# A change to a kernel

A Trainium2 kernel in raw Bass. Each change is traced through the code before it is run; then its result is given, and at the end why.

## The inputs

From the reference program:

~~~python
kernel_name = 'mk_lm_tower_d2_tok_ids1024_r4_20c446'
~~~

The reference program's inputs, by name, type and shape:

~~~text
x: int32 [16, 128]
L0_tok_weight: float32 [50257, 256]
L0_attn_Wqkv: float32 [768, 256]
L0_attn_bqkv: float32 [768]
L0_attn_Wout: float32 [256, 256]
L0_attn_bout: float32 [256]
L0_attn_gamma: float32 [256]
L0_attn_beta: float32 [256]
L0_ffn_CB: float32 [256, 256]
L0_ffn_SCB: float32 [256]
L0_ffn_bias: float32 [256]
L1_attn_Wq: float32 [256, 256]
L1_attn_bq: float32 [256]
L1_attn_Wk: float32 [256, 256]
L1_attn_bk: float32 [256]
L1_attn_Wv: float32 [256, 256]
L1_attn_bv: float32 [256]
L1_attn_Wo: float32 [256, 256]
L1_attn_bo: float32 [256]
L1_attn_proj: float32 [64, 16]
L1_attn_W1: float32 [1024, 256]
L1_attn_b1: float32 [1024]
L1_attn_W2: float32 [256, 1024]
L1_attn_b2: float32 [256]
L1_attn_g2: float32 [256]
L1_attn_be2: float32 [256]
L1_attn_g3: float32 [256]
L1_attn_be3: float32 [256]
L1_ffn_router_w: float32 [8, 256]
L1_ffn_expert_gate: float32 [8, 256, 512]
L1_ffn_expert_up: float32 [8, 256, 512]
L1_ffn_expert_down: float32 [8, 512, 256]
L1_ffn_shared_gate: float32 [256, 512]
L1_ffn_shared_up: float32 [256, 512]
L1_ffn_shared_down: float32 [512, 256]
~~~

## The kernel

This version passes the check below. Parts that the changes do not touch are left out, as marked.

~~~python
from contextlib import ExitStack
import concourse.bass as bass
from concourse import mybir
ALU = mybir.AluOpType
ACT = mybir.ActivationFunctionType
AX = mybir.AxisListType
F32 = mybir.dt.float32
F16 = mybir.dt.float16
F32R = mybir.dt.float32r
U32 = mybir.dt.uint32
I32 = mybir.dt.int32
MAX = bass.bass_isa.ReduceOp.max
P = 128
MOE_SLOTS = 2
# ... lines 15 to 22 stand in the diff
ROWS = ["v0_bias", "out0_bias", "gamma0", "beta0", "ffn0_scb", "ffn0_bias",
        "v1_bias", "out1_bias", "g2", "be2", "b2", "g3", "be3"]
def bass_lm_tower(nc, idx, table, w_qk0, w_v0, w_out0, cb, w_qk1, w_v1, w_out1, proj, w_ff1, w_ff2,
                  w_router, w_shared_gate, w_shared_up, w_shared_down, w_experts, rows, cols, ident, causal,
                  head_sum, before, out):
    D = table.shape[1]
    T = idx.shape[1]
    KD = D // P
    HEADS, DH = 16, D // 16
    PAIRS = HEADS // 2
    M = proj.shape[1]
    FF1 = w_ff1.shape[2]
    KF = FF1 // P
    F = w_shared_gate.shape[2]
    KE = F // P
    E = w_router.shape[2]
    V1 = DH + 1
# ... lines 40 to 47 left out
    with ExitStack() as ctx:
        def sb(name, shape, dt=F32):
            return ctx.enter_context(nc.sbuf_tensor(name, shape, dt))
        def sem(name):
            return ctx.enter_context(nc.semaphore(name))
# ... lines 53 to 58 left out
        id_sb = sb("id_sb", [P, P])
# ... lines 60 to 63 left out
        ln_eps = sb("ln_eps", [P, 1])
        cols_sb = sb("cols_sb", [P, cols.shape[1]])
        spare = [RESIDENT * EXPERT, E * EXPERT]
        def overlaid(k, n):
            at = spare[0]
# ... lines 69 to 84 left out
        row = {n: rows_sb[:, i, :] for i, n in enumerate(ROWS)}
        at = [0]
        def columns(n):
            at[0] += n
            return cols_sb[:, at[0] - n:at[0]]
# ... lines 90 to 94 left out
        partition = columns(1)
        yA, tmpA, preA = sb("yA", [P, D]), sb("tmpA", [P, D]), sb("preA", [P, D])
        yTA = sb("yTA", [P, KD, P])
# ... lines 98 to 104 stand in the diff
        qkB = sb("qkB", [P, 4, P])
# ... lines 106 to 116 stand in the diff
        gC = sb("gC", [P, F])
        tC = sb("tC", [P, F])
        hT = sb("hT", [P, KE, P])
# ... lines 120 to 127 stand in the diff
        top = sb("top", [P, 4])
        psA = ctx.enter_context(nc.psum_tensor("psA", [P, 3, 512], F32))
        psB = ctx.enter_context(nc.psum_tensor("psB", [P, 3, 512], F32))
        psC = ctx.enter_context(nc.psum_tensor("psC", [P, 2, 512], F32))
# ... lines 132 to 141 left out
        flatS = S_sb[:].rearrange("p b a n -> p (b a n)")
        tile_expert = sb("tile_expert", [P, SORTED_TILES], I32)[:]
        tile_row = sb("tile_row", [P, SORTED_TILES], I32)[:]
        sorted_dram = nc.dram_tensor("sorted_rows", [(E * SPAN + 1) * P, ROW], F32, kind="Internal").ap()
        names = """idx_loaded small_loaded vectors_loaded zero_ready consts_ready gathered_rest
# ... lines 147 to 157 stand in the diff
        pad_tile_stored table_ready xT_psum xT_ready eg_psum eu_psum
        tanh_eg eh_ready ehT_psum ehT_ready ey_psum ey_ready eg_ready
        table_step prepared unused""".split()
# ... lines 161 to 168 stand in the diff
        x_loaded = [sem(f"x_loaded{s}") for s in range(MOE_SLOTS)]
        home_loaded = [sem(f"home_loaded{s}") for s in range(MOE_SLOTS)]
        home_stored = [sem(f"home_stored{s}") for s in range(MOE_SLOTS)]
        xm = [yA[:], yB[:]]
        xT = [yTA[:], yTB[:]]
        eg1 = [kf[:].rearrange("p h m -> p (h m)")[:, 0:F], qf[:].rearrange("p h m -> p (h m)")[:, 0:F]]
        eg2 = [kf[:].rearrange("p h m -> p (h m)")[:, F:2 * F], qf[:].rearrange("p h m -> p (h m)")[:, F:2 * F]]
        eh = [xA[:], sqB[:]]
        ehT = [qkA[:], qkB[:]]
        ey = [tmpA[:], tmpB[:]]
        banks_of = [[psA[:, 0, :], psA[:, 1, :], psA[:, 2, :], psC[:, 0, :]],
                    [psB[:, 0, :], psB[:, 1, :], psB[:, 2, :], psC[:, 1, :]]]
        def flat(v):
# ... lines 182 to 189 stand in the diff
            return v.unsqueeze(2).broadcast_to([P, HEADS, n])
        def run_steps(engine, order):
            def step(u, active):
                for p, stage in order:
                    if p in active:
                        stage(u - p)
# ... lines 196 to 206 left out
        def _(sp):
            sp.dma_start(idx_sb[:], idx).then_inc(S["idx_loaded"], 16)
            for dst, src in ((id_sb[:], ident), (cols_sb[:], cols)):
                sp.dma_start(dst, src).then_inc(S["small_loaded"], 16)
            for dst, src in ((qk0_sb, w_qk0), (v0_sb, w_v0)):
                sp.dma_start(dst, src).then_inc(S["qkv0_loaded"], 16)
# ... lines 213 to 217 left out
            for h in range(8):
                sp.dma_start(proj_sb[DH * h:DH * h + DH, M * h:M * h + M], proj).then_inc(S["proj_loaded"], 16)
            for dst, src in ((cb_sb, cb), (qk1_sb, w_qk1), (v1w_sb, w_v1), (hsum_sb[:], head_sum), (out1_sb, w_out1)):
                sp.dma_start(dst, src).then_inc(S["middle_loaded"], 16)
            for dst, src in ((ff1_sb, w_ff1), (ff2_sb, w_ff2), (router_sb[:], w_router), (sg_sb, w_shared_gate),
                             (su_sb, w_shared_up), (sd_sb, w_shared_down), (before_sb[:], before)):
                sp.dma_start(dst, src).then_inc(S["last_loaded"], 16)
            sp.wait_ge(S["pads_ready"], 2)
            sp.dma_start(sorted_dram[E * SPAN * P:, :], pads[:]).then_inc(S["pad_tile_stored"], 16)
            def load_experts(first, last, done):
                for e in range(first, last):
                    sp.dma_start(we[:, e * EXPERT:(e + 1) * EXPERT], w_experts[e]).then_inc(S[done], 16)
# ... lines 230 to 274 left out
        def _(pool):
            pool.memset(pow_half[:], -0.5).then_inc(S["zero_ready"], 1)
            pool.memset(ln_eps[:], LN_EPS).then_inc(S["zero_ready"], 1)
            pool.memset(proj_sb[:], 0.0).then_inc(S["zero_ready"], 1)
# ... lines 279 to 286 stand in the diff
                pool.indirect_dma_start(out=H[:, t, :], out_offset=None, in_=table,
                                        in_offset=bass.IndirectOffsetOnAxis(ap=idx_sb[:, t:t + 1], axis=0)
                                        ).then_inc(done, 16)
# ... lines 290 to 294 left out
            for t in range(GATHERED_ALONE):
                gather(t, gathered[t])
            pool.wait_ge(S["zero_ready"], 3)
# ... lines 298 to 305 stand in the diff
            def ahead_A(t):
                if isinstance(t, int):
                    pool.wait_ge(S["vectors_loaded"], 16)
# ... lines 309 to 312 left out
                pool.tensor_tensor(preA[:], H[:, t, :], row["beta0"], ALU.add).then_inc(S["preA_ready"], 1)
            def ahead_A2(t):
                pool.tensor_tensor(preA[:], H[:, t, :], row["ffn0_bias"], ALU.add).then_inc(S["preA2_ready"], 1)
            def ahead_B(t):
                pool.wait_ge(src_ready[3], t + 1)
                pool.tensor_tensor(preB[:], yB[:], row["out1_bias"], ALU.add).then_inc(S["preB_ready"], 1)
# ... lines 319 to 322 left out
            def ahead_C(t):
                pool.wait_ge(S["x1_ready"], t + 1)
                pool.tensor_tensor(preC[:], x1[:], row["b2"], ALU.add).then_inc(S["preC_ready"], 1)
                pool.tensor_tensor(H[:, t, :], H[:, t, :], row["be3"], ALU.add).then_inc(S["hC_ahead"], 1)
            def scatter(t):
                pool.wait_ge(S["slot_ready"], t * 2 + 2)
                pool.wait_ge(S["tile_done"], t + 1)
                pool.sem_inc(S["unused"], 1)
# ... lines 331 to 337 stand in the diff
                (A, inverse_deviation(1)), (A, inverse_deviation(2)), (A, ahead_A2), (B, inverse_deviation(4)),
                (C, scatter),
# ... lines 340 to 358 left out
        def _(act):
            def operand(k, dst, src):
                def stage(t):
                    act.wait_ge(srcT_psum[k], t + 1)
                    act.activation(flat(dst[:]), src[:, 0:D], ACT.Copy).then_inc(srcT_ready[k], 1)
                return stage
            def round_before(t):
                if isinstance(t, int) and t == 0:
                    act.wait_ge(S["last_loaded"], 16 * 7)
                    act.activation(before16[:], before_sb[:], ACT.Copy).then_inc(S["before_ready"], 1)
            def exp_min(t):
                act.wait_ge(S["xmin_ready"], t + 1)
                act.activation(qz[:].rearrange("p a b n -> p (a b n)"), qz[:].rearrange("p a b n -> p (a b n)"),
                               ACT.Exp).then_inc(S["exp_ready"], 1)
            def square(t):
                act.wait_ge(S["qk1_ready"], t + 1)
                act.activation(flat(sqB[:]), flat(qkB[:]), ACT.Square).then_inc(S["square_ready"], 1)
            def high_qk(t):
                act.wait_ge(S["qk1_ready"], t + 1)
                act.activation(flat(qkR[:, 0]), flat(qkB[:]), ACT.Copy).then_inc(S["qk_high"], 1)
            def high_proj(t):
                if isinstance(t, int) and t == 0:
                    act.wait_ge(S["proj_scaled"], 1)
                    act.activation(projR[:, 0], proj_sb[:], ACT.Copy).then_inc(S["proj_high"], 1)
            def read_xk(t):
                act.wait_ge(S["xk_psum"], t + 1)
                act.activation(flat(kf[:]), psB[:, 1:3, :].rearrange("p b n -> p (b n)"), ACT.Copy
                               ).then_inc(S["xk_read"], 1)
            def exp_q(t):
                act.wait_ge(S["qexp_in"], t + 1)
                act.activation(flat(qf[:]), flat(qf[:]), ACT.Exp).then_inc(S["qfeat_ready"], 1)
            def exp_k(t):
                act.wait_ge(S["kexp_in"], t + 1)
                act.activation(flat(kf[:]), flat(kf[:]), ACT.Exp).then_inc(S["kexp_out"], 1)
            def read_qT(t):
# ... lines 394 to 399 stand in the diff
                    for f in range(4 * half, 4 * half + 4):
                        act.activation(ffT[:, f, :], psC[:, 1 - half, f % 4 * P:f % 4 * P + P], ACT.Relu,
                                       bias=b1_col[:, f:f + 1]).then_inc(S["ff_ready"], 1)
                return stage
            def tanh_top(t):
                act.wait_ge(S["logit_read"], t + 1)
                act.activation(top[:, 1:2], top[:, 0:1], ACT.Tanh, scale=0.5).then_inc(S["tanh_top"], 1)
            def tanh_gate(t):
                act.wait_ge(S["gate_psum"], t + 1)
                act.activation(tC[:], psC[:, 0, :], ACT.Tanh, scale=0.5).then_inc(S["tanh_gate"], 1)
            act.wait_ge(S["small_loaded"], 16 * 2)
# ... lines 411 to 419 stand in the diff
                    act.wait_ge(S["xT_psum"], j + 1)
                    act.activation(flat(xT[s]), banks_of[s][0][:, 0:D], ACT.Copy).then_inc(S["xT_ready"], 1)
            def expert_tiles(i, following):
# ... lines 423 to 427 left out
                for s, j in tiles_of(i):
                    act.wait_ge(S["ehT_psum"], j + 1)
                    act.activation(flat(ehT[s]), banks_of[s][3], ACT.Copy).then_inc(S["ehT_ready"], 1)
# ... lines 431 to 436 left out
        def _(dve):
            links = [0, 0, 0]
            def link(p, t, ins):
                links[p] += 1
                ins.then_inc(dve_step[p], 1)
                dve.wait_ge(dve_step[p], t * LINKS[p] + links[p])
            def begins(p):
                assert links[p] in (0, LINKS[p]), (p, links)
                links[p] = 0
            def norm_stats(k, p, src, t):
                dve.sem_inc(S["unused"], 1)
                link(p, t, dve.bn_stats(stats[:, k], src))
                dve.sem_inc(S["unused"], 1)
                dve.bn_aggr(mv[:, k], stats[:, k]).then_inc(var_ready[k], 1)
# ... lines 451 to 465 stand in the diff
                    dve.wait_ge(gathered[t], 16)
                else:
                    dve.wait_ge(S["gathered_rest"], 16 * (T - GATHERED_ALONE))
                norm_stats(0, 0, H[:, t, :], t)
            def a_norm(t):
                normalise(yA[:], H[:, t, :], 0, t).then_inc(src_ready[0], 1)
            def a_qkv(t):
                dve.wait_ge(S["qk0_psum"], t + 1)
                link(0, t, dve.tensor_tensor(xA[:], by4(psA[:, 1, :]), chunk_bias(qk0_bias, 4), ALU.add))
# ... lines 475 to 481 stand in the diff
                                                    in1=qz[:].rearrange("p a b n -> p (a b) n"),
                                                    op0=ALU.max, op1=ALU.add))
                for a in range(2):
                    link(0, t, dve.tensor_scalar(qz[:, :, a, :], qkA[:, 0:KD, :], FEAT_EPS, parity[:, a:a + 1],
                                                 ALU.add, ALU.mult))
                dve.tensor_scalar(qkA[:, KD:4, :], qkA[:, KD:4, :], FEAT_EPS, None,
                                  ALU.add).then_inc(S["qk0_ready"], 1)
            def a_mask(t):
                for b in range(4):
                    dve.wait_ge(S["scores_psum"], t * 4 + (b + 1))
# ... lines 492 to 500 stand in the diff
                norm_stats(1, 0, tmpA[:], t)
            def a_residual(t):
                link(0, t, normalise(tmpA[:], tmpA[:], 1, t))
                link(0, t, dve.tensor_tensor(tmpA[:], tmpA[:], row["gamma0"], ALU.mult))
                dve.wait_ge(S["preA_ready"], t + 1)
                link(0, t, dve.tensor_tensor(H[:, t, :], tmpA[:], preA[:], ALU.add))
                norm_stats(2, 0, H[:, t, :], t)
            def a_norm2(t):
                normalise(yA[:], H[:, t, :], 2, t).then_inc(src_ready[2], 1)
            def a_ffn(t):
# ... lines 511 to 513 left out
                link(0, t, dve.tensor_tensor(H[:, t, :], tmpA[:], preA[:], ALU.add))
# ... lines 515 to 517 left out
            def b_norm(t):
                normalise(yB[:], H[:, t, :], 3, t).then_inc(src_ready[3], 1)
            def b_qkv(t):
                dve.wait_ge(S["qk1_psum"], t + 1)
# ... lines 522 to 528 stand in the diff
                                  ).then_inc(S["qk_split"], 1)
            def b_kmax(t):
                dve.wait_ge(S["diag_psum"], t + 1)
                dve.tensor_copy(flat(diag[:]), psB[:, 0, 0:2 * HEADS]).then_inc(S["diag_read"], 1)
                dve.wait_ge(S["xk_read"], t + 1)
                dve.tensor_reduce(kmax[:, 0, :], kf[:], AX.X, ALU.max).then_inc(S["kmax_ready"], 1)
            def b_q(t):
                xq = psB[:, 0:2, :].rearrange("p b (h m) -> p (b h) m", m=M)
                dve.wait_ge(S["xq_psum"], t + 1)
                link(1, t, dve.tensor_reduce(qmax[:, 0, :], xq, AX.X, ALU.max))
                link(1, t, dve.tensor_tensor(qmax[:, 1, :], qmax[:, 0, :], diag[:, 0, :], ALU.add))
                dve.tensor_tensor(qf[:], xq, by_head(qmax[:, 1, :], M), ALU.subtract).then_inc(S["qexp_in"], 1)
            def b_k(t):
                dve.wait_ge(S["kmax_all"], t + 1)
                link(1, t, dve.tensor_tensor(kmax[:, 2, :], kmax[:, 1, :], diag[:, 1, :], ALU.add))
                dve.tensor_tensor(kf[:], kf[:], by_head(kmax[:, 2, :], M), ALU.subtract).then_inc(S["kexp_in"], 1)
            def b_keps(t):
                dve.wait_ge(S["kexp_out"], t + 1)
# ... lines 547 to 559 stand in the diff
                link(1, t, dve.tensor_tensor(tmpB[:], psB[:, 1, 0:D], preB[:], ALU.add))
                norm_stats(4, 1, tmpB[:], t)
            def b_x(t):
                link(1, t, normalise(tmpB[:], tmpB[:], 4, t))
                link(1, t, dve.tensor_tensor(tmpB[:], tmpB[:], row["g2"], ALU.mult))
                dve.tensor_tensor(x1[:], tmpB[:], row["be2"], ALU.add).then_inc(S["x1_ready"], 1)
# ... lines 566 to 571 left out
            def c_residual(t):
# ... lines 573 to 577 left out
            def c_norm(t):
                normalise(yC[:], H[:, t, :], 6, t).then_inc(src_ready[6], 1)
            def c_logits(t):
# ... lines 581 to 584 left out
            def c_choose(t):
# ... lines 586 to 589 left out
            def c_slot(t):
# ... lines 591 to 599 left out
            def c_hidden(t):
                dve.wait_ge(S["tanh_top"], t + 1)
# ... lines 602 to 604 left out
                dve.wait_ge(S["tanh_gate"], t + 1)
                link(2, t, dve.scalar_tensor_tensor(out=gC[:], in0=tC[:], scalar=1.0, in1=psC[:, 0, :],
                                                    op0=ALU.add, op1=ALU.mult))
                dve.wait_ge(S["up_psum"], t + 1)
                dve.scalar_tensor_tensor(out=flat(hT[:]), in0=gC[:], scalar=0.5, in1=psC[:, 1, :],
                                         op0=ALU.mult, op1=ALU.mult).then_inc(S["hT_ready"], 1)
            def c_down(t):
                dve.wait_ge(S["down_psum"], t + 1)
                link(2, t, dve.tensor_tensor(send[:, D:2 * D], psC[:, 0, 0:D], H[:, t, :], ALU.add))
                dve.sem_inc(S["tile_done"], 1)
            def prepare(t):
# ... lines 616 to 622 stand in the diff
                    dve.wait_ge(S["prepared"], 3)
            def prepare_proj(t):
                if isinstance(t, int) and t == 0:
                    dve.wait_ge(S["proj_loaded"], 16 * 8)
                    dve.tensor_scalar(proj_sb[:], proj_sb[:], float(DH) ** -0.25, None,
                                      ALU.mult).then_inc(S["proj_scaled"], 1)
            def low_proj(t):
                if isinstance(t, int) and t == 0:
                    dve.wait_ge(S["proj_high"], 1)
                    dve.tensor_tensor(projR[:, 1], proj_sb[:], projR[:, 0].bitcast(F32), ALU.subtract
                                      ).then_inc(S["proj_split"], 1)
            dve.wait_ge(S["small_loaded"], 16 * 2)
# ... lines 635 to 643 stand in the diff
                steps[0] += 1
                ins.then_inc(S["table_step"], 1)
                dve.wait_ge(S["table_step"], steps[0])
            first_tile, need, behind = rt[:, 0:E], rt[:, E:2 * E], [rt[:, 2 * E:3 * E], rt[:, 3 * E:4 * E]]
            count, shift = rt[:, 4 * E:5 * E], rt[:, 5 * E:6 * E]
# ... lines 649 to 661 left out
            src, d = need, 1
            while d < E:
                dst = behind[0] if src is not behind[0] else behind[1]
                then(dve.tensor_copy(dst[:, 0:d], src[:, 0:d]))
                then(dve.tensor_tensor(dst[:, d:E], src[:, d:E], src[:, 0:E - d], ALU.add))
                src, d = dst, 2 * d
# ... lines 668 to 683 left out
            def expert_tiles(i):
                for s, j in tiles_of(i):
                    dve.wait_ge(S["tanh_eg"], j + 1)
                    dve.scalar_tensor_tensor(out=eg2[s], in0=eg1[s], scalar=1.0, in1=banks_of[s][1],
                                             op0=ALU.add, op1=ALU.mult).then_inc(S["eg_ready"], 1)
                    dve.wait_ge(S["eg_ready"], j + 1)
                    dve.wait_ge(S["eu_psum"], j + 1)
                    dve.scalar_tensor_tensor(out=flat(eh[s]), in0=eg2[s], scalar=0.5, in1=banks_of[s][2],
                                             op0=ALU.mult, op1=ALU.mult).then_inc(S["eh_ready"], 1)
# ... lines 693 to 701 left out
        def _(pe):
            def matmul(o, a, b, start, stop):
                return pe.matmul(o, a, b, start=start, stop=stop)
            def transposed(k, dst, src):
                def stage(t):
                    pe.wait_ge(S["x1_ready"] if k == 5 else src_ready[k], t + 1)
                    if k == 5:
                        pe.wait_ge(S["tile_done"], t)
                    for c in range(KD):
                        ins = pe.transpose(dst[:, c * P:(c + 1) * P], src[:, c * P:(c + 1) * P], id_sb[:])
                    ins.then_inc(srcT_psum[k], 1)
                return stage
            def by_token(o, a, b, chunks):
                for c in range(chunks):
                    ins = matmul(o, a[:, c, :], b[:, c, :], c == 0, c == chunks - 1)
                return ins
            def by_channel(bank, yT, w, blocks):
                for n, m in enumerate(blocks):
                    for c in range(KD):
                        ins = matmul(bank[:, n * P:(n + 1) * P], w[:, c, m * P:(m + 1) * P], yT[:, c, :],
                                     c == 0, c == KD - 1)
                return ins
            def a_qkv(t):
                pe.wait_ge(srcT_ready[0], t + 1)
                by_channel(psA[:, 1, :], yTA, qk0_sb, range(4)).then_inc(S["qk0_psum"], 1)
                by_token(psA[:, 2, 0:D], yTA, v0_sb, KD).then_inc(S["v0_psum"], 1)
            def a_scores(b):
# ... lines 729 to 735 stand in the diff
                    for half in range(2):
                        ins = matmul(psA[:, b % 3, half * 256:half * 256 + 256], qkA[rows_of, KD + half, :],
# ... lines 738 to 753 stand in the diff
            def a_ffn(t):
                pe.wait_ge(srcT_ready[2], t + 1)
                by_token(psA[:, 1, 0:D], yTA, cb_sb, KD).then_inc(S["ffn0_psum"], 1)
            def b_qkv(t):
                pe.wait_ge(srcT_ready[3], t + 1)
                by_channel(psB[:, 1, :], yTB, qk1_sb, range(4)).then_inc(S["qk1_psum"], 1)
                by_token(psB[:, 2, 0:D], yTB, v1w_sb, KD).then_inc(S["v1_psum"], 1)
            def features(bank, chunk):
                for n, (x, w) in enumerate(((0, 0), (0, 1), (1, 0))):
                    ins = matmul(bank, qkR[:, x, chunk, :], projR[:, w], n == 0, n == 2)
                return ins
            def b_diag(t):
                pe.wait_ge(S["square_ready"], t + 1)
                for c in range(4):
                    ins = matmul(psB[:, 0, 8 * c:8 * c + 8], sqB[:, c, :], hsum_sb[:], True, True)
                ins.then_inc(S["diag_psum"], 1)
            def b_k(t):
                pe.wait_ge(S["v1_ready"], t + 1)
                pe.wait_ge(S["qk_split"], t + 1)
                for c in range(KD):
                    ins = features(psB[:, 1 + c, :], KD + c)
                ins.then_inc(S["xk_psum"], 1)
            def b_q(t):
                pe.wait_ge(S["diag_read"], t + 1)
                pe.wait_ge(S["xk_read"], t + 1)
                for c in range(KD):
                    ins = features(psB[:, c, :], c)
                ins.then_inc(S["xq_psum"], 1)
            def b_qT(t):
                pe.wait_ge(S["qfeat_ready"], t + 1)
                for pair in range(PAIRS):
                    ins = pe.transpose(psB[:, pair // 4, pair % 4 * P:pair % 4 * P + P],
                                       flat(qf[:])[:, pair * P:(pair + 1) * P], id_sb[:])
                ins.then_inc(S["qT_psum"], 1)
            def b_ctx(quarter):
                def stage(t):
# ... lines 790 to 810 stand in the diff
            def c_ff1(half):
                def stage(t):
                    pe.wait_ge(srcT_ready[5], t + 1)
                    by_channel(psC[:, 1 - half, :], yTC, ff1_sb, range(4 * half, 4 * half + 4)
                               ).then_inc(S["ff1_psum"], 1)
                return stage
            def c_ff2(half):
                def stage(t):
                    pe.wait_ge(S["ff_ready"], t * KF + KF)
                    for c in range(KF // 2 * half, KF // 2 * (half + 1)):
                        ins = matmul(psC[:, 1, 0:D], ffT[:, c, :], ff2_sb[:, c, :], c == 0, c == KF - 1)
                    ins.then_inc(S["ff2_psum"], 1)
                return stage
            def c_gate(t):
                pe.wait_ge(srcT_ready[6], t + 1)
                by_token(psC[:, 1, 0:E], yTC, router_sb, KD).then_inc(S["logit_psum"], 1)
                by_channel(psC[:, 0, :], yTC, sg_sb, range(KE)).then_inc(S["gate_psum"], 1)
            def c_up(t):
                pe.wait_ge(S["logit_read"], t + 1)
                by_channel(psC[:, 1, :], yTC, su_sb, range(KE)).then_inc(S["up_psum"], 1)
            def c_count(t):
# ... lines 832 to 834 left out
                matmul(psC[:, 1, E:2 * E], ones_sb[:], onehot[:], True, True).then_inc(S["count_psum"], 1)
            def c_down(t):
                pe.wait_ge(S["hT_ready"], t + 1)
                by_token(psC[:, 0, 0:D], hT, sd_sb, KE).then_inc(S["down_psum"], 1)
            def once(stage, name, value):
                def first(t):
                    if not isinstance(t, int) or t == 0:
                        pe.wait_ge(S[name], value)
                    stage(t)
                return first
            pe.wait_ge(S["small_loaded"], 16 * 2)
            run_steps(pe, [
                (C, transposed(5, psC[:, 0, :], x1)), (C, once(c_ff1(0), "last_loaded", 16 * 7)),
# ... lines 848 to 859 stand in the diff
            pe.wait_ge(S["experts_loaded"], 16 * RESIDENT)
            pe.wait_ge(S["late_loaded"], 16 * (E - RESIDENT))
            def transpose_x(i):
                for s, _ in tiles_of(i):
                    pe.wait_ge(x_loaded[s], i * 16 + 16)
                    for c in range(KD):
                        ins = pe.transpose(banks_of[s][0][:, c * P:(c + 1) * P], xm[s][:, c * P:(c + 1) * P], id_sb[:])
                    ins.then_inc(S["xT_psum"], 1)
            def expert_tiles(i, following):
                expert = [pe.value_load(tile_expert[0:1, bass.ds(j, 1)], min_val=0, max_val=E - 1)
                          for _, j in tiles_of(i)]
                for s, j in tiles_of(i):
                    pe.wait_ge(S["xT_ready"], j + 1)
                    for b, at, done in ((1, GATE, "eg_psum"), (2, UP, "eu_psum")):
                        for c in range(KD):
                            ins = matmul(banks_of[s][b], xT[s][:, c, :],
                                         we[:, bass.ds(expert[s] * EXPERT + (at + c * F), F)], c == 0, c == KD - 1)
                        ins.then_inc(S[done], 1)
                for k in following:
                    transpose_x(k)
                for s, j in tiles_of(i):
                    pe.wait_ge(S["eh_ready"], j + 1)
                    for c in range(KE):
                        ins = pe.transpose(banks_of[s][3][:, c * P:(c + 1) * P], eh[s][:, c, :], id_sb[:])
                    ins.then_inc(S["ehT_psum"], 1)
                for s, j in tiles_of(i):
                    pe.wait_ge(S["ehT_ready"], j + 1)
                    for c in range(KE):
                        ins = matmul(banks_of[s][3][:, 0:D], ehT[s][:, c, :],
                                     we[:, bass.ds(expert[s] * EXPERT + (DOWN + c * D), D)], c == 0, c == KE - 1)
                    ins.then_inc(S["ey_psum"], 1)
# ... lines 891 to 896 left out
def kernel(**inputs):
# ... lines 898 to 905 left out
    D = a["L0_tok_weight"].shape[1]
    E = a["L1_ffn_router_w"].shape[0]
# ... lines 908 to 949 left out
~~~

## The check

Each version is built for the chip and then run in the instruction-level simulator with its race detector on. The run must end, and the outputs must be finite and agree with the reference within bounds. A version can fail by a data race, a semaphore race, a deadlock, NaN or inf, wrong values, a read of memory that it has not written, or a refusal by the build. The simulator fills memory that was never written with NaN and refuses most reads of bytes that still belong to an earlier tile.

## Change 1, to the kernel above

~~~diff
--- before.py
+++ after.py
@@ -15,8 +15,9 @@
 PIECES = 3
 LN, TR = 7, 7
 A, B, C = range(PIECES)
+LN_PIECE = [A, A, A, B, B, C, C]
 GATHERED_ALONE = 3
-LINKS = [15, 10, 20]
+LINKS = [13, 8, 20]
 LN_EPS = 1e-5
 FEAT_EPS = 1e-4
 EPS_K = 1e-4
@@ -98,7 +99,10 @@
         qkA = sb("qkA", [P, 4, P])
         xA = sb("xA", [P, 4, P])
         qz = sb("qz", [P, KD, 2, P])
-        voA = sb("voA", [P, HEADS, V1])
+        vz = sb("vz", [P, 2, D])
+        den_oneA = sb("den_oneA", [P, 4, 32])
+        rdenA = sb("rdenA", [P, 2, 4, 2])
+        denA, rdenTA = yA[:, 0:P], tmpA
         S_sb = sb("S_sb", [P, 4, 4, P])
         yB, tmpB, preB = sb("yB", [P, D]), sb("tmpB", [P, D]), sb("preB", [P, D])
         yTB = sb("yTB", [P, KD, P])
@@ -106,11 +110,13 @@
         sqB = sb("sqB", [P, 4, P])
         qkR = sb("qkR", [P, 2, 4, P], F32R)
         projR = sb("projR", [P, 2, 8 * M], F32R)
-        voB = sb("voB", [P, HEADS, V1])
+        voB = sb("voB", [P, PAIRS, 2, 32])
+        rdenB = sb("rdenB", [P, HEADS])
+        denB, rdenTB = yB, tmpB
         kf = sb("kf", [P, HEADS, M])
         qf = sb("qf", [P, HEADS, M])
         qfT = sb("qfT", [P, PAIRS, P])
-        ctxbd = sb("ctxbd", [P, PAIRS, 2 * V1])
+        ctxbd = sb("ctxbd", [P, PAIRS, 2, 32])
         x1, yC, tmpC, preC = sb("x1", [P, D]), sb("yC", [P, D]), sb("tmpC", [P, D]), sb("preC", [P, D])
         yTC = sb("yTC", [P, KD, P])
         ffT = sb("ffT", [P, KF, P])
@@ -120,8 +126,6 @@
         stats = sb("stats", [P, 7, 6])
         mv = sb("mv", [P, 7, 2])
         rstd = sb("rstd", [P, 7, 2])
-        denA = sb("denA", [P, 2, HEADS])
-        denB = sb("denB", [P, 2, HEADS])
         diag = sb("diag", [P, 2, HEADS])
         kmax = sb("kmax", [P, 3, HEADS])
         qmax = sb("qmax", [P, 2, HEADS])
@@ -147,11 +151,12 @@
         qkv0_loaded out0_loaded middle_loaded last_loaded proj_loaded proj_scaled proj_high proj_split
         before_ready qk_high qk_split
         experts_loaded late_loaded
-        qk0_psum v0_psum xmin_ready exp_ready qk0_ready v0_ready scores_psum scores_masked heads0_psum
-        out0_psum preA_ready
+        qk0_psum v0_psum xmin_ready exp_ready qk0_ready v0_ready scores_psum scores_masked den0_psum
+        den0_out den0T_psum rden0_ready rden0T_psum rden0T_out out0_psum preA_ready
         ffn0_psum preA2_ready qk1_psum v1_psum qk1_ready v1_ready square_ready diag_psum diag_read
         xk_psum xk_read kmax_ready kmax_all kexp_in kexp_out kfeat_ready xq_psum qexp_in qfeat_ready
-        qT_psum qT_ready ctx_psum ctx_ready heads1_psum preB_ready out1_psum
+        qT_psum qT_ready ctx_psum ctx_ready den1_psum den1_out den1T_psum rden1_ready
+        rden1T_psum rden1T_out preB_ready out1_psum
         x1_ready preC_ready hC_ahead ff1_psum ff_ready ff2_psum
         logit_psum logit_read tanh_top gate_psum up_psum tanh_gate hT_ready down_psum tile_done
         onehot_ready count_psum slot_ready scattered pads_ready pads_known pads_stored
@@ -161,8 +166,8 @@
         S = {n: sem(n) for n in names}
         var_ready = [sem(f"var{k}_ready") for k in range(LN)]
         rstd_ready = [sem(f"rstd{k}_ready") for k in range(LN)]
-        src_ready = [sem(f"src{k}_ready") for k in range(TR)]
-        srcT_psum = [sem(f"src{k}T_psum") for k in range(TR)]
+        src_ready = {k: sem(f"src{k}_ready") for k in (0, 2, 3, 6)}
+        srcT_psum = {k: sem(f"src{k}T_psum") for k in (0, 2, 3, 5, 6)}
         srcT_ready = [sem(f"src{k}T_ready") for k in range(TR)]
         dve_step = [sem(f"dve_step_{x}") for x in "ABC"]
         gathered = [sem(f"gathered{t}") for t in range(GATHERED_ALONE)]
@@ -182,8 +187,6 @@
             return v.rearrange("p a n -> p (a n)")
         def by4(v):
             return v.rearrange("p (a n) -> p a n", a=4)
-        def heads(b):
-            return b[:, 0:HEADS * V1].rearrange("p (h v) -> p h v", h=HEADS)
         def chunk_bias(col, n):
             return col.unsqueeze(2).broadcast_to([P, n, P])
         def by_head(v, n):
@@ -279,8 +282,12 @@
             pool.memset(pads[:], 0.0).then_inc(S["pads_ready"], 1)
             pool.memset(ones_sb[:], 1.0).then_inc(S["consts_ready"], 1)
             pool.memset(ctxbd[:], 0.0).then_inc(S["consts_ready"], 1)
-            pool.memset(voA[:], 1.0).then_inc(S["consts_ready"], 1)
+            pool.memset(vz[:], 0.0).then_inc(S["consts_ready"], 1)
+            pool.memset(den_oneA[:], 0.0).then_inc(S["consts_ready"], 1)
             pool.memset(voB[:], 1.0).then_inc(S["consts_ready"], 1)
+            pool.wait_ge(S["consts_ready"], 5)
+            for i in range(4):
+                pool.memset(den_oneA[:, i, i:i + 1], 1.0).then_inc(S["consts_ready"], 1)
             pool.wait_ge(S["pads_ready"], 1)
             pool.memset(pads[:, 2 * D:ROW].bitcast(U32), NOWHERE).then_inc(S["pads_ready"], 1)
             def gather(t, done):
@@ -298,8 +305,9 @@
             def inverse_deviation(k):
                 def stage(t):
                     pool.wait_ge(var_ready[k], t + 1)
-                    pool.tensor_tensor(rstd[:, k, 0:1], mv[:, k, 1:2], ln_eps[:], ALU.add).then_inc(pool_ln[k], 1)
-                    pool.wait_ge(pool_ln[k], t + 1)
+                    p = LN_PIECE[k]
+                    pool.tensor_tensor(rstd[:, k, 0:1], mv[:, k, 1:2], ln_eps[:], ALU.add).then_inc(pool_ln[p], 1)
+                    pool.wait_ge(pool_ln[p], t * LN_PIECE.count(p) + 1 + LN_PIECE[:k].count(p))
                     pool.tensor_tensor(rstd[:, k, 1:2], rstd[:, k, 0:1], pow_half[:],
                                        ALU.pow).then_inc(rstd_ready[k], 1)
                 return stage
@@ -331,7 +339,7 @@
                 pool.indirect_dma_start(out=sorted_dram, in_=send[:], in_offset=None,
                                         out_offset=bass.IndirectOffsetOnAxis(ap=slot_u[:], axis=0)
                                         ).then_inc(S["scattered"], 16)
-            pool_ln = [sem(f"pool_ln{k}") for k in range(LN)]
+            pool_ln = [sem(f"pool_ln_{x}") for x in "ABC"]
             run_steps(pool, [
                 (C, ahead_C), (B, inverse_deviation(3)), (A, inverse_deviation(0)), (A, ahead_A), (B, ahead_B),
                 (B, reduce_kmax), (C, inverse_deviation(5)), (C, inverse_deviation(6)), (A, gather_rest),
@@ -394,6 +402,19 @@
                 act.wait_ge(S["qT_psum"], t + 1)
                 act.activation(flat(qfT[:]), psB[:, 0:2, :].rearrange("p b n -> p (b n)"),
                                ACT.Copy, bias=EPS_K).then_inc(S["qT_ready"], 1)
+            def read_den0(t):
+                act.wait_ge(S["den0_psum"], t + 1)
+                act.activation(denA, psA[:, 1, D:D + P], ACT.Copy, bias=4 * FEAT_EPS).then_inc(S["den0_out"], 1)
+            def read_rden0(t):
+                act.wait_ge(S["rden0T_psum"], t + 1)
+                act.activation(rdenTA[:], psA[:, 0, 0:D], ACT.Copy).then_inc(S["rden0T_out"], 1)
+            def read_den1(t):
+                act.wait_ge(S["den1_psum"], t + 1)
+                act.wait_ge(S["preB_ready"], t + 1)
+                act.activation(denB[:], psB[:, 2, D:2 * D], ACT.Copy).then_inc(S["den1_out"], 1)
+            def read_rden1(t):
+                act.wait_ge(S["rden1T_psum"], t + 1)
+                act.activation(rdenTB[:], psB[:, 1, 0:D], ACT.Copy).then_inc(S["rden1T_out"], 1)
             def relu(half):
                 def stage(t):
                     act.wait_ge(S["ff1_psum"], t * 2 + (half + 1))
@@ -411,9 +432,9 @@
             run_steps(act, [
                 (C, operand(5, yTC, psC[:, 0, :])), (B, operand(3, yTB, psB[:, 0, :])),
                 (A, operand(0, yTA, psA[:, 0, :])), (B, square), (B, high_qk), (C, relu(0)), (A, exp_min),
-                (C, relu(1)), (B, read_xk), (B, exp_q), (B, exp_k), (A, operand(1, yTA, psA[:, 2, :])),
-                (A, round_before), (B, read_qT), (C, operand(6, yTC, psC[:, 0, :])), (C, tanh_top), (C, tanh_gate),
-                (B, operand(4, yTB, psB[:, 0, :])), (A, high_proj), (A, operand(2, yTA, psA[:, 0, :])),
+                (C, relu(1)), (B, read_xk), (B, exp_q), (B, exp_k), (A, read_den0), (A, read_rden0),
+                (A, round_before), (B, read_qT), (B, read_den1), (C, operand(6, yTC, psC[:, 0, :])), (C, tanh_top),
+                (B, read_rden1), (C, tanh_gate), (A, high_proj), (A, operand(2, yTA, psA[:, 0, :])),
             ])
             def read_xT(i):
                 for s, j in tiles_of(i):
@@ -451,15 +472,8 @@
             def normalise(dst, src, k, t):
                 dve.wait_ge(rstd_ready[k], t + 1)
                 return dve.tensor_scalar(dst, src, mv[:, k, 0:1], rstd[:, k, 1:2], ALU.subtract, ALU.mult)
-            def weighted_mean(p, t, bank, den, eps, dst, k):
-                h = heads(bank)
-                link(p, t, dve.tensor_scalar(den[:, 0, :], h[:, :, DH], eps, None, ALU.add))
-                link(p, t, dve.reciprocal(den[:, 1, :], den[:, 0, :]))
-                dve.tensor_tensor(dst[:].rearrange("p (h c) -> p h c", h=HEADS), h[:, :, 0:DH],
-                                  by_head(den[:, 1, :], DH), ALU.mult).then_inc(src_ready[k], 1)
-            def values(dst, bank, bias, done):
-                dve.tensor_tensor(dst[:, :, 0:DH], bank[:, 0:D].rearrange("p (h c) -> p h c", h=HEADS),
-                                  bias.rearrange("p (h c) -> p h c", h=HEADS), ALU.add).then_inc(S[done], 1)
+            def by_parity(v):
+                return v.rearrange("p (g a c) -> p a g c", a=2, c=DH)
             def a_stats(t):
                 begins(0)
                 if isinstance(t, int) and t < GATHERED_ALONE:
@@ -475,7 +489,9 @@
                 dve.tensor_scalar(qz[:].rearrange("p a b n -> p (a b) n"), xA[:], 0.0, None,
                                   ALU.min).then_inc(S["xmin_ready"], 1)
                 dve.wait_ge(S["v0_psum"], t + 1)
-                values(voA, psA[:, 2, :], row["v0_bias"], "v0_ready")
+                for a in range(2):
+                    dve.tensor_tensor(by_parity(vz[:, a, :])[:, a], by_parity(psA[:, 2, 0:D])[:, a],
+                                      by_parity(row["v0_bias"])[:, a], ALU.add).then_inc(S["v0_ready"], 1)
             def a_elu(t):
                 dve.wait_ge(S["exp_ready"], t + 1)
                 link(0, t, dve.scalar_tensor_tensor(out=qkA[:], in0=xA[:], scalar=0.0,
@@ -492,9 +508,14 @@
                     dve.tensor_tensor(S_sb[:, b], by4(psA[:, b % 3, :]),
                                       causal_sb[:].unsqueeze(1).broadcast_to([P, 4, P]), ALU.mult
                                       ).then_inc(S["scores_masked"], 1)
+            def a_rden(t):
+                dve.wait_ge(S["den0T_psum"], t + 1)
+                dve.reciprocal(rdenA[:].rearrange("p f b a -> p b f a"),
+                               psA[:, 2, 0:P].rearrange("p (b r) -> p b r", b=4)[:, :, 0:4].rearrange(
+                                   "p b (f a) -> p b f a", f=2)).then_inc(S["rden0_ready"], 1)
             def a_mean(t):
-                dve.wait_ge(S["heads0_psum"], t * 4 + 4)
-                weighted_mean(0, t, psA[:, 1, :], denA, 4 * FEAT_EPS, tmpA, 1)
+                dve.wait_ge(S["rden0T_out"], t + 1)
+                dve.tensor_tensor(flat(yTA[:]), psA[:, 1, 0:D], rdenTA[:], ALU.mult).then_inc(srcT_ready[1], 1)
             def a_out(t):
                 dve.wait_ge(S["out0_psum"], t + 1)
                 link(0, t, dve.tensor_tensor(tmpA[:], psA[:, 0, 0:D], row["out0_bias"], ALU.add))
@@ -522,7 +543,9 @@
                 dve.tensor_tensor(qkB[:], by4(psB[:, 1, :]), chunk_bias(qk1_bias, 4), ALU.add
                                   ).then_inc(S["qk1_ready"], 1)
                 dve.wait_ge(S["v1_psum"], t + 1)
-                values(voB, psB[:, 2, :], row["v1_bias"], "v1_ready")
+                dve.tensor_tensor(voB[:, :, 0, :], psB[:, 2, 0:D].rearrange("p (q c) -> p q c", q=PAIRS),
+                                  row["v1_bias"].rearrange("p (q c) -> p q c", q=PAIRS),
+                                  ALU.add).then_inc(S["v1_ready"], 1)
             def b_low_qk(t):
                 dve.wait_ge(S["qk_high"], t + 1)
                 dve.tensor_tensor(flat(qkR[:, 1]), flat(qkB[:]), flat(qkR[:, 0]).bitcast(F32), ALU.subtract
@@ -547,13 +570,17 @@
                 dve.tensor_scalar(kf[:], kf[:], EPS_K, None, ALU.add).then_inc(S["kfeat_ready"], 1)
             def b_ctx(t):
                 dve.wait_ge(S["ctx_psum"], t * 4 + 4)
-                pairs = psB[:, 2, 0:PAIRS * 2 * V1].rearrange("p (a v) -> p a v", a=PAIRS)
+                pairs = psB[:, 2, :].rearrange("p (q n v) -> p q n v", q=PAIRS, n=2)
                 for a in range(2):
-                    dve.tensor_copy(ctxbd[M * a:M * a + M, :, V1 * a:V1 * a + V1],
-                                    pairs[M * a:M * a + M, :, V1 * a:V1 * a + V1]).then_inc(S["ctx_ready"], 1)
+                    dve.tensor_copy(ctxbd[M * a:M * a + M, :, :, DH * a:DH * a + DH],
+                                    pairs[M * a:M * a + M, :, :, DH * a:DH * a + DH]).then_inc(S["ctx_ready"], 1)
+            def b_rden(t):
+                dve.wait_ge(S["den1T_psum"], t + 1)
+                dve.reciprocal(rdenB[:], psB[:, 0, 0:D].rearrange("p (h c) -> p h c", h=HEADS)[:, :, 0]
+                               ).then_inc(S["rden1_ready"], 1)
             def b_mean(t):
-                dve.wait_ge(S["heads1_psum"], t * 4 + 4)
-                weighted_mean(1, t, psB[:, 2, :], denB, 0.0, tmpB, 4)
+                dve.wait_ge(S["rden1T_out"], t + 1)
+                dve.tensor_tensor(flat(yTB[:]), psB[:, 2, 0:D], rdenTB[:], ALU.mult).then_inc(srcT_ready[4], 1)
             def b_out(t):
                 dve.wait_ge(S["out1_psum"], t + 1)
                 dve.wait_ge(S["preB_ready"], t + 1)
@@ -616,7 +643,7 @@
                 if isinstance(t, int) and t == 0:
                     dve.tensor_copy(base[:], start_row).then_inc(S["prepared"], 1)
                     dve.tensor_copy(token[:], partition).then_inc(S["prepared"], 1)
-                    dve.wait_ge(S["consts_ready"], 4)
+                    dve.wait_ge(S["consts_ready"], 9)
                     dve.wait_ge(S["vectors_loaded"], 16)
                     dve.tensor_scalar(row["ffn0_scb"], row["ffn0_scb"], 1.0 / 127.0, None,
                                       ALU.mult).then_inc(S["prepared"], 1)
@@ -635,9 +662,9 @@
             run_steps(dve, [
                 (B, b_stats), (A, a_stats), (B, b_norm), (A, a_norm), (A, prepare), (B, b_qkv), (A, a_qkv),
                 (B, b_low_qk), (A, a_elu), (B, b_kmax), (A, prepare_proj), (A, a_mask), (B, b_q), (B, b_k), (C, c_ff),
-                (B, b_keps), (A, a_mean), (C, c_residual), (B, b_ctx), (C, c_norm), (A, a_out), (B, b_mean),
-                (A, a_residual), (C, c_logits), (C, c_choose), (A, a_norm2), (C, c_hidden), (B, b_out), (C, c_slot),
-                (B, b_x), (A, a_ffn), (A, low_proj), (C, c_down),
+                (B, b_keps), (A, a_rden), (A, a_mean), (C, c_residual), (B, b_ctx), (C, c_norm), (B, b_rden), (A, a_out),
+                (B, b_mean), (A, a_residual), (C, c_logits), (C, c_choose), (A, a_norm2), (C, c_hidden), (B, b_out),
+                (C, c_slot), (B, b_x), (A, a_ffn), (A, low_proj), (C, c_down),
             ])
             steps = [0]
             def then(ins):
@@ -729,7 +756,7 @@
                 def stage(t):
                     if b == 0:
                         pe.wait_ge(S["qk0_ready"], t + 1)
-                        pe.wait_ge(S["v0_ready"], t + 1)
+                        pe.wait_ge(S["v0_ready"], t * 2 + 2)
                     if b == 3:
                         pe.wait_ge(S["scores_masked"], t * 4 + 1)
                     rows_of = slice(32 * b, 32 * b + 32)
@@ -738,16 +765,31 @@
                                      qz[rows_of, half].rearrange("p a n -> p (a n)"), True, True)
                     ins.then_inc(S["scores_psum"], 1)
                 return stage
-            def a_heads(b):
-                def stage(t):
-                    pe.wait_ge(S["scores_masked"], t * 4 + max(b + 1, 2))
-                    for half in range(2):
-                        for a in range(2):
-                            h = 2 * (4 * half + b) + a
-                            ins = matmul(heads(psA[:, 1, :])[:, h, :], S_sb[:, b, 2 * half + a, :], voA[:, h, :],
-                                         True, True)
-                    ins.then_inc(S["heads0_psum"], 1)
-                return stage
+            def a_num(t):
+                pe.wait_ge(S["v0_ready"], t * 2 + 2)
+                pe.wait_ge(S["scores_masked"], t * 4 + 4)
+                for half in range(2):
+                    for a in range(2):
+                        for b in range(4):
+                            at = half * P + 32 * b
+                            ins = matmul(psA[32 * b:32 * b + 32, 1, half * P:half * P + P], vz[:, a, at:at + 32],
+                                         S_sb[:, b, 2 * half + a, :], a == 0, a == 1)
+            def a_den(t):
+                for i in range(4):
+                    for b in range(4):
+                        ins = matmul(psA[32 * b:32 * b + 32, 1, D:D + P], den_oneA[:, i, :], S_sb[:, b, i, :],
+                                     i == 0, i == 3)
+                ins.then_inc(S["den0_psum"], 1)
+            def a_denT(t):
+                pe.wait_ge(S["den0_out"], t + 1)
+                pe.transpose(psA[:, 2, 0:P], denA, id_sb[:]).then_inc(S["den0T_psum"], 1)
+            def a_rdenT(t):
+                pe.wait_ge(S["rden0_ready"], t + 1)
+                for half in range(2):
+                    ins = pe.transpose(psA[:, 0, half * P:half * P + P],
+                                       rdenA[:, half].rearrange("p b a -> p (b a)").unsqueeze(2).broadcast_to(
+                                           [P, 8, DH]), id_sb[:])
+                ins.then_inc(S["rden0T_psum"], 1)
             def a_out(t):
                 pe.wait_ge(srcT_ready[1], t + 1)
                 by_token(psA[:, 0, 0:D], yTA, out0_sb, KD).then_inc(S["out0_psum"], 1)
@@ -790,21 +832,31 @@
                     if quarter == 0:
                         pe.wait_ge(S["kfeat_ready"], t + 1)
                     for pair in range(2 * quarter, 2 * quarter + 2):
-                        ins = matmul(psB[:, 2, pair * 2 * V1:(pair + 1) * 2 * V1],
-                                     flat(kf[:])[:, pair * P:(pair + 1) * P],
-                                     flat(voB[:, 2 * pair:2 * pair + 2, :]), True, True)
+                        ins = matmul(psB[:, 2, pair * 64:pair * 64 + 64], flat(kf[:])[:, pair * P:(pair + 1) * P],
+                                     flat(voB[:, pair]), True, True)
                     ins.then_inc(S["ctx_psum"], 1)
                 return stage
-            def b_heads(quarter):
-                def stage(t):
-                    if quarter == 0:
-                        pe.wait_ge(S["ctx_ready"], t * 2 + 2)
-                        pe.wait_ge(S["qT_ready"], t + 1)
-                    for pair in range(2 * quarter, 2 * quarter + 2):
-                        ins = matmul(psB[:, 2, pair * 2 * V1:(pair + 1) * 2 * V1], qfT[:, pair, :],
-                                     ctxbd[:, pair, :], True, True)
-                    ins.then_inc(S["heads1_psum"], 1)
-                return stage
+            def b_heads(t):
+                pe.wait_ge(S["ctx_ready"], t * 2 + 2)
+                pe.wait_ge(S["qT_ready"], t + 1)
+                for n in range(2):
+                    for pair in range(PAIRS):
+                        i, j = pair // 4, pair % 4
+                        at = n * D + i * P
+                        ins = matmul(psB[32 * j:32 * j + 32, 2, at:at + P], ctxbd[:, pair, n, :], qfT[:, pair, :],
+                                     True, True)
+                ins.then_inc(S["den1_psum"], 1)
+            def b_denT(t):
+                pe.wait_ge(S["den1_out"], t + 1)
+                for c in range(KD):
+                    ins = pe.transpose(psB[:, 0, c * P:(c + 1) * P], denB[:, c * P:(c + 1) * P], id_sb[:])
+                ins.then_inc(S["den1T_psum"], 1)
+            def b_rdenT(t):
+                pe.wait_ge(S["rden1_ready"], t + 1)
+                for c in range(KD):
+                    ins = pe.transpose(psB[:, 1, c * P:(c + 1) * P],
+                                       rdenB[:, 8 * c:8 * c + 8].unsqueeze(2).broadcast_to([P, 8, DH]), id_sb[:])
+                ins.then_inc(S["rden1T_psum"], 1)
             def b_out(t):
                 pe.wait_ge(srcT_ready[4], t + 1)
                 by_token(psB[:, 1, 0:D], yTB, out1_sb, KD).then_inc(S["out1_psum"], 1)
@@ -848,12 +900,11 @@
                 (B, transposed(3, psB[:, 0, :], yB)), (A, transposed(0, psA[:, 0, :], yA)),
                 (B, once(b_qkv, "middle_loaded", 16 * 5)), (A, once(a_qkv, "qkv0_loaded", 16 * 2)), (B, b_diag),
                 (C, c_ff1(1)), (B, once(b_k, "proj_split", 1)), (A, once(a_scores(0), "out0_loaded", 16 * 2)),
-                (A, a_scores(1)), (B, b_q), (A, a_scores(2)), (A, a_scores(3)), (A, a_heads(0)), (C, c_ff2(0)),
-                (A, a_heads(1)), (C, c_ff2(1)), (A, a_heads(2)), (A, a_heads(3)), (B, b_qT), (B, b_ctx(0)),
-                (A, transposed(1, psA[:, 2, :], tmpA)), (B, b_ctx(1)), (B, b_ctx(2)), (B, b_ctx(3)), (A, a_out),
-                (B, b_heads(0)), (B, b_heads(1)), (C, transposed(6, psC[:, 0, :], yC)), (B, b_heads(2)),
-                (B, b_heads(3)), (C, c_gate), (B, transposed(4, psB[:, 0, :], tmpB)), (C, c_up), (B, b_out),
-                (A, transposed(2, psA[:, 0, :], yA)), (C, once(c_count, "before_ready", 1)),
+                (A, a_scores(1)), (B, b_q), (A, a_scores(2)), (A, a_scores(3)), (C, c_ff2(0)), (C, c_ff2(1)),
+                (A, a_num), (A, a_den), (B, b_qT), (A, a_denT), (B, b_ctx(0)), (B, b_ctx(1)), (A, a_rdenT),
+                (B, b_ctx(2)), (B, b_ctx(3)), (A, a_out), (C, transposed(6, psC[:, 0, :], yC)), (B, b_heads),
+                (C, c_gate), (B, b_denT), (C, c_up), (B, b_rdenT),
+                (A, transposed(2, psA[:, 0, :], yA)), (C, once(c_count, "before_ready", 1)), (B, b_out),
                 (A, once(a_ffn, "middle_loaded", 16 * 5)), (C, c_down),
             ])
             pe.wait_ge(S["table_ready"], 1)
~~~

### Trace

1. Hunks in order.
 - `LN_PIECE` is new; `LINKS` goes from 15, 10 to 13, 8.
 - Buffers: `voA` becomes `vz`, `den_oneA` and `rdenA`. `denA` and `rdenTA` alias `yA` and `tmpA`; `denB` and `rdenTB` alias `yB` and `tmpB`. `voB` and `ctxbd` are reshaped to 8x2x32.
 - Semaphores: twelve den/rden names come in, the two heads names go, `src_ready` and `srcT_psum` become dicts, and `pool_ln` is per piece.
 - Pool: new memsets on `consts_ready`, awaited at 9 by DVE; `inverse_deviation` gets a new count.
 - ACT: `read_den0`, `read_rden0`, `read_den1`, `read_rden1` replace operands 1 and 4.
 - DVE: `by_parity`, `a_rden`, `a_mean`, `b_rden`, `b_mean`, `b_ctx`, and a new order.
 - PE: `a_num`, `a_den`, `a_denT`, `a_rdenT`, `b_heads`, `b_denT`, `b_rdenT`, and a new order.

2. Link counts. The removed `weighted_mean` held two `link` calls and served A and B once each: 15-2=13 and 10-2=8. The new means link nothing. The constants agree.

3. `consts_ready`. The memsets of `ones_sb`, `ctxbd`, `vz`, `den_oneA`, `voB` give 5; Pool waits for 5, then the four column memsets give 9. Only Pool's first five can satisfy that 5. `prepare` waits for 9 ahead of DVE's `a_qkv`, so `vz` is zeroed before its parity halves are written. PE reads `den_oneA` only after `scores_masked`, which DVE raises later. Closed.

4. `pool_ln`. For A at t=0, k=0,1,2 wait for 1,2,3; at t=1 for 4,5,6. For B, k=3,4 wait for 2t+1 and 2t+2; for C, k=5,6 the same. Pool's list issues each piece's k in ascending order, so one engine increments and waits in step.

5. Layer 0 arithmetic. `a_num` puts half, b at channels 128·half+32b, which are heads 8·half+2b+a. `vz[:, a]` keeps only parity a, so two accumulating matmuls give both heads. Does a `start` of half 1 clear half 0's partial sums? In each bank x quadrant, half 0 has already run both a=0 and a=1, and clearing bits leaves data (the Trainium skill, PSUM page). `a_den` writes row 32b+i, columns 256..383 of bank 1. The bias `4 * FEAT_EPS` makes unused rows nonzero. `a_rden` picks r=0..3 as (f a) and stores [f, b, a], so each half's order is its eight heads. The values agree with the former mean.

6. Layer 0 hazards. `read_den0` overwrites `yA`: its readers in `transposed(0)` precede `a_den` on PE, where matmuls complete in program order. `a_denT` uses bank 2 and `a_rdenT` bank 0, both free once `scores_masked` reaches 4t+4. `tmpA` is overwritten by ACT after `rden0_ready`, hence after DVE's previous `a_ffn`. `yTA` is rewritten by DVE after PE's `a_qkv`, through that same chain. No unordered pair here.

7. Layer 1 data. The ctx product fills 8·64=512 columns of bank 2. `b_ctx` copies the diagonal blocks; `b_heads` puts numerators in columns 0..255 and replicated denominators in 256..511, after `ctx_ready` 2t+2. `read_den1` waits for `preB_ready`, since Pool reads `yB`. `b_denT` and `b_rdenT` use banks 0 and 1, freed by `qT_ready`. Sound as data flow.

8. Queue order: can the new waits be met in listed order? `run_steps` issues `for p, stage in order: if p in active: stage(u - p)`, so each engine follows its list within step u. Take u=2: A has t=2, B has t=1, C has t=0.
 - PE through `a_out`: `a_denT` needs `den0_out`, which ACT gives after `exp_k`; `a_rdenT` needs DVE's `a_rden`, after `b_keps`; `a_out` needs `a_mean`, after `read_rden0`. All producers stand ahead of anything that needs later PE work. Met.
 - PE `transposed(6)` needs `c_norm`, which DVE reaches after `b_ctx`. Met. `b_heads` then raises `den1_psum` to 2; ACT does `read_den1`, then operand 6; PE does `c_gate` and `b_denT`. Met.

9. Next on PE is `(C, c_up)`, before `(B, b_rdenT)`. `c_up(0)` begins `pe.wait_ge(S["logit_read"], t + 1)`, needing 1. Who raises `logit_read`? The bodies of `c_logits` and `c_choose` are left out. The quantity is read from PSUM bank psC 1, which `c_gate` wrote at `logit_psum`. GpSimd has no PSUM access, no printed ACT stage increments it, and ACT's `tanh_top` waits on it. The increment therefore sits on DVE, in a stage after `c_norm` of the same tile, since `c_gate` depends on `c_norm`.

10. Which DVE stages follow `c_norm`? The new list reads `(C, c_norm), (B, b_rden), (A, a_out), (B, b_mean), (A, a_residual), (C, c_logits), (C, c_choose)`. `b_rden(1)` gets `den1T_psum` and passes; `a_out(2)` passes. `b_mean(1)` begins `dve.wait_ge(S["rden1T_out"], t + 1)`, needing 2. Only ACT's `read_rden1` raises it, after `rden1T_psum` 2, which only PE's `b_rdenT(1)` raises.

11. Could `logit_read` come from `b_rden` or `a_out` instead? Both are printed as belonging to B and A and touch psB and psA; neither reads logits. Could the count already be met? Step 2 is C's first tile, so the semaphore stands at 0 and needs 1. The cycle closes: PE `c_up(0)` waits for DVE `c_logits(0)`, queued behind `b_mean(1)`, which waits for ACT `read_rden1(1)`, which waits for PE `b_rdenT(1)`, queued behind `c_up(0)`.

12. ACT holds a second form of the cycle: its list has `(C, tanh_top), (B, read_rden1)`, and `tanh_top(0)` waits for `logit_read` 1 as well. The removed list had `transposed(4)` ahead of `c_up`, but `b_mean` then waited only for `heads1_psum`, raised before `c_gate`; the new mean depends on PE work placed after `c_up`.

13. Is the overlap of B and C certain? With 2048 tokens in 128-row tiles there are 16 tiles; B is active at u=1..16 and C from u=2, so step 2 has both. At u=1 B alone passes. Queues are in order, and only LDWEIGHTS is pulled ahead on PE, so no reordering frees `b_rdenT`.

14. Remaining places. SBUF grows by about 3.2 KiB per partition and semaphores by a net one; neither total can be formed from the printed lines. The transposes with a zero-step broadcast input are a possible build refusal, but the Trainium skill does not say. The certain fault on every schedule is the three-engine wait cycle at the first step with B and C active, so a hang is forecast.

Verdict before the run: it deadlocks (chance of passing: 4 in 100).

### Result

The version was refused by the build.

~~~text
AssertionError: matmul: the stationary operand (lhsT) lowers to [[16, 128], [1, 8], [0, 16]], which must be a [K, M] pattern with exactly one free dimension (got 3 dims including the partition dim); slice or rearrange lhsT so its free dims merge (the compiler back end: "RHS AP can only have one free dimension")
  line 898, in _: run_steps(pe, [
  line 200, in run_steps: step(u, range(u + 1))
  line 198, in step: stage(u - p)
  line 789, in a_rdenT: ins = pe.transpose(psA[:, 0, half * P:half * P + P],
~~~

## Trying a fix

Step 14 named this refusal only as a possibility. In `a_rdenT` the half of `rdenA` becomes the stationary operand: 128 partitions of row step 16, then `[1, 8]` values and `[0, 16]` repeats (`DH`), two free dims that cannot merge. `broadcast_to([P, 8, DH])` sets it off, and `b_rdenT` repeats the slip. One cure is to have the repeats in memory. `xA` is dead after `a_elu` and `sqB` after `b_diag`, so the reciprocals can write all 256 columns there without new space; psB bank 0 already holds layer 1's denominators replicated. Layer 0 takes one reciprocal per half, so `rden0_ready` counts two per tile. Behind the refusal stands the wait cycle of steps 9 to 12: `b_rdenT` must precede `c_up`, and `read_rden1` must precede `tanh_top`.

~~~diff
--- before.py
+++ after.py
@@ -102,5 +102,5 @@
         vz = sb("vz", [P, 2, D])
         den_oneA = sb("den_oneA", [P, 4, 32])
-        rdenA = sb("rdenA", [P, 2, 4, 2])
+        rdenA = xA[:, 0:2, :]
         denA, rdenTA = yA[:, 0:P], tmpA
         S_sb = sb("S_sb", [P, 4, 4, P])
@@ -112,5 +112,5 @@
         projR = sb("projR", [P, 2, 8 * M], F32R)
         voB = sb("voB", [P, PAIRS, 2, 32])
-        rdenB = sb("rdenB", [P, HEADS])
+        rdenB = sqB[:, 0:KD, :]
         denB, rdenTB = yB, tmpB
         kf = sb("kf", [P, HEADS, M])
@@ -434,6 +434,6 @@
                 (A, operand(0, yTA, psA[:, 0, :])), (B, square), (B, high_qk), (C, relu(0)), (A, exp_min),
                 (C, relu(1)), (B, read_xk), (B, exp_q), (B, exp_k), (A, read_den0), (A, read_rden0),
-                (A, round_before), (B, read_qT), (B, read_den1), (C, operand(6, yTC, psC[:, 0, :])), (C, tanh_top),
-                (B, read_rden1), (C, tanh_gate), (A, high_proj), (A, operand(2, yTA, psA[:, 0, :])),
+                (A, round_before), (B, read_qT), (B, read_den1), (C, operand(6, yTC, psC[:, 0, :])), (B, read_rden1),
+                (C, tanh_top), (C, tanh_gate), (A, high_proj), (A, operand(2, yTA, psA[:, 0, :])),
             ])
             def read_xT(i):
@@ -511,7 +511,8 @@
             def a_rden(t):
                 dve.wait_ge(S["den0T_psum"], t + 1)
-                dve.reciprocal(rdenA[:].rearrange("p f b a -> p b f a"),
-                               psA[:, 2, 0:P].rearrange("p (b r) -> p b r", b=4)[:, :, 0:4].rearrange(
-                                   "p b (f a) -> p b f a", f=2)).then_inc(S["rden0_ready"], 1)
+                for half in range(2):
+                    dve.reciprocal(rdenA[:, half, :].rearrange("p (b a c) -> p b a c", b=4, c=DH),
+                                   psA[:, 2, 0:P].rearrange("p (b r) -> p b r", b=4)[:, :, 2 * half:2 * half + 2]
+                                   .unsqueeze(3).broadcast_to([P, 4, 2, DH])).then_inc(S["rden0_ready"], 1)
             def a_mean(t):
                 dve.wait_ge(S["rden0T_out"], t + 1)
@@ -577,5 +578,5 @@
             def b_rden(t):
                 dve.wait_ge(S["den1T_psum"], t + 1)
-                dve.reciprocal(rdenB[:], psB[:, 0, 0:D].rearrange("p (h c) -> p h c", h=HEADS)[:, :, 0]
+                dve.reciprocal(rdenB, psB[:, 0, 0:D].rearrange("p (c n) -> p c n", c=KD)
                                ).then_inc(S["rden1_ready"], 1)
             def b_mean(t):
@@ -785,9 +786,7 @@
                 pe.transpose(psA[:, 2, 0:P], denA, id_sb[:]).then_inc(S["den0T_psum"], 1)
             def a_rdenT(t):
-                pe.wait_ge(S["rden0_ready"], t + 1)
+                pe.wait_ge(S["rden0_ready"], t * 2 + 2)
                 for half in range(2):
-                    ins = pe.transpose(psA[:, 0, half * P:half * P + P],
-                                       rdenA[:, half].rearrange("p b a -> p (b a)").unsqueeze(2).broadcast_to(
-                                           [P, 8, DH]), id_sb[:])
+                    ins = pe.transpose(psA[:, 0, half * P:half * P + P], rdenA[:, half, :], id_sb[:])
                 ins.then_inc(S["rden0T_psum"], 1)
             def a_out(t):
@@ -855,6 +854,5 @@
                 pe.wait_ge(S["rden1_ready"], t + 1)
                 for c in range(KD):
-                    ins = pe.transpose(psB[:, 1, c * P:(c + 1) * P],
-                                       rdenB[:, 8 * c:8 * c + 8].unsqueeze(2).broadcast_to([P, 8, DH]), id_sb[:])
+                    ins = pe.transpose(psB[:, 1, c * P:(c + 1) * P], rdenB[:, c, :], id_sb[:])
                 ins.then_inc(S["rden1T_psum"], 1)
             def b_out(t):
@@ -904,5 +902,5 @@
                 (A, a_num), (A, a_den), (B, b_qT), (A, a_denT), (B, b_ctx(0)), (B, b_ctx(1)), (A, a_rdenT),
                 (B, b_ctx(2)), (B, b_ctx(3)), (A, a_out), (C, transposed(6, psC[:, 0, :], yC)), (B, b_heads),
-                (C, c_gate), (B, b_denT), (C, c_up), (B, b_rdenT),
+                (C, c_gate), (B, b_denT), (B, b_rdenT), (C, c_up),
                 (A, transposed(2, psA[:, 0, :], yA)), (C, once(c_count, "before_ready", 1)), (B, b_out),
                 (A, once(a_ffn, "middle_loaded", 16 * 5)), (C, c_down),
~~~

Each stationary operand becomes 128 contiguous columns, one free dim. With the two list moves, `b_rden`, `b_rdenT`, `read_rden1` and `b_mean` complete before anything waits for `logit_read`, so the cycle opens. The aliases need no space; their next writes follow the transposes through `rden0T_out` and `rden1T_out`. Left-out uses of `xA` or `sqB`, the three-dim broadcast reciprocal, or a race first reached now remain possible, but a pass is more likely than not. Chance of passing: 73 in 100.

The patched version passed the check.

The run confirms that the build takes the contiguous operands and that the patched version ends with right values; it was not run on a chip. The patch cures the refusal. The two list moves were not tested alone, and their cycle and the free use of `xA` and `sqB` rest partly on left-out lines. "`b_rdenT` must precede `c_up`, and `read_rden1` must precede `tanh_top`" is too strong: `b_mean` behind `c_choose` would also open both forms of that cycle. The four stages need not "complete before anything waits for `logit_read`" either: `c_up` may already wait while `read_rden1` and `b_mean` are unfinished. The moves open the cycle because none of the four is queued behind such a wait of its step. The small `rdenA` and `rdenB` buffers are given up.

## Why change 1 failed

The deciding rule comes from the message: a stationary operand (lhsT) is a [K, M] pattern with exactly one free dimension. A step of 1 followed by a step of 0 cannot merge into one, and the build stopped in `a_rdenT`, the first of the two stages whose transposes broke the rule.

Before the change, `transposed` read contiguous slices of `tmpA` and `tmpB`, and the broadcast of the reciprocals, `by_head(den[:, 1, :], DH)`, was an input of a DVE `tensor_tensor`, not a stationary operand.

On a chip. The build refuses this version, so no program exists and nothing reaches a chip.

The trace in hindsight. Step 14 went wrong. It named "The transposes with a zero-step broadcast input" as a possible refusal and left them without lowering the pattern. The matmul page of the Trainium skill says that a transpose is a matmul with the data as one operand. Writing out 8 at step 1 and 16 at step 0 would have shown two free dimensions. Step 5 passed over the same operand.

The cycle in steps 9 to 13 was never run. The order of its printed stages is read correctly, but `c_logits` and `c_choose` are left out, so the raiser of `logit_read` is inferred. The patched version moves `b_rdenT` ahead of `c_up` and `read_rden1` ahead of `tanh_top`, so it does not have that cycle; its pass does not show that the cycle would have hung. Step 14 was also wrong to rank a deadlock first, since a refused operand is met before any run.

To carry over. When a change feeds a broadcast or rearranged view straight to a transpose or matmul as the stationary operand, write out its [step, count] list and check that the free dimensions merge into one.
